# A change to a kernel

A Trainium2 kernel in raw Bass. Each change is traced through the code before it is run; then its result is given, and at the end why.

## The inputs

From the reference program:

~~~python
kernel_name = 'mk_xattn_ffn_d1_seqx_r4_c53b2c'
~~~

The reference program's inputs, by name, type and shape:

~~~text
x: float32 [4, 512, 512]
ctx_512: float32 [4, 512, 128]
L0_xattn_Wq: float32 [128, 128]
L0_xattn_Wk: float32 [128, 128]
L0_xattn_gamma_raw: float32 []
L0_ffn_w_gate: float32 [2048, 512]
L0_ffn_w_up: float32 [2048, 512]
L0_ffn_w_down: float32 [512, 2048]
~~~

## The kernel

This version passes the check below. Parts that the changes do not touch are left out, as marked.

~~~python
from contextlib import ExitStack
import concourse.bass as bass
from concourse import mybir
P = 128
F32 = mybir.dt.float32
BF16 = mybir.dt.bfloat16
I32 = mybir.dt.int32
I16 = mybir.dt.int16
I8 = mybir.dt.int8
U8 = mybir.dt.uint8
ALU = mybir.AluOpType
ACT = mybir.ActivationFunctionType
AX = mybir.AxisListType
BIG = 3.0e38
HEADS, TOP_K_RATIO = 4, 0.3
LN_EPS, RMS_EPS, Q_EPS = 1e-5, 1e-6, 1e-5
def build(nc, x, ctx_h, Wq, Wk, gamma_raw, w_gate, w_up, w_down, out):
    B, N, D = x.shape
    DM = ctx_h.shape[2]
    F = w_gate.shape[0]
    NT = N // P
    KD = D // P
    KF = F // P
    HF = F // 2
    TILES = B * NT
    GROUP = 2048
    K_TOP = max(1, int(N * TOP_K_RATIO))
    SIM_SCALE = 1.0 / (float(DM // HEADS) ** 0.5 * HEADS)
    AIM = K_TOP - 4.5
    START_Z = 0.525
    STEPS = (1 / 170, 1 / 250, 1 / 250, 1 / 500)
    ROUNDS = 4
    ACT_LAST = (1, 2, 3)
    BISECTIONS = 300
    WARM = 11
    assert NT == 4 and DM == P and F == 2048 and N == D == 512
    with ExitStack() as stack:
        def sb(name, shape, dt=F32):
            return stack.enter_context(nc.sbuf_tensor(name, shape, dt))
        def ps(name, shape, dt=F32):
            return stack.enter_context(nc.psum_tensor(name, shape, dt))
        def sem(name):
            return stack.enter_context(nc.semaphore(name))
        X = sb("X", [P, B, NT, D])
        C = sb("C", [P, B, NT, DM])
        WgT = sb("WgT", [P, F // P, KD, P], BF16)
        WuT = sb("WuT", [P, F // P, KD, P], BF16)
        WdT = sb("WdT", [P, KF, D], BF16)
        identf = sb("identf", [P, P])
        onesf = sb("onesf", [P, P])
        wqk = sb("wqk", [P, 2, DM])
        M = sb("M", [P, DM])
# ... lines 53 to 60 left out
        STAGE = [S0, S1, S0]
        QUANT = [WdT[:, :, :].rearrange("p k d -> p (k d)").rearrange("p (g s f) -> p g s f", g=4, s=2)]
# ... lines 63 to 66 left out
        hq = S1b[:, 0:2 * F].rearrange("p (a f) -> p a f", a=2)
        hqT = S1b[:, 2 * F:4 * F].rearrange("p (a k m) -> p a k m", a=2, k=KF)
        sg = sb("sg", [P, 2, HF])
        junk_h = sb("junk_h", [P, F], I8)
        junk_c = sb("junk_c", [P, NT, N], I8)
        junk_x = sb("junk_x", [P, 2, N], I8)
        junk_w = [d_[:, :, :, :].rearrange("p a k d -> p (a k d)").rearrange("p (g f) -> p g f", g=4)
                  for d_ in (WuT, WuT)]
        junk_w.append(WdT[:, :, :].rearrange("p k d -> p (k d)").rearrange("p (g f) -> p g f", g=4))
        hT = sb("hT", [P, N])
        GT = sb("GT", [P, N])
        ROWS = [sb(f"rows{k}", [P, NT, N]) for k in range(2)]
        SIG = sb("sig", [P, NT, N])
# ... lines 80 to 92 left out
        flag = sb("flag", [P, 2])
        brk = sb("brk", [P, 7, NT])
        xs = sb("xs", [P, 9, NT])
        sumx, ssx, amx, var_x, rr, m_x, dx, amf, qsx = (xs[:, k, :] for k in range(9))
        gsc = sb("gsc", [P, 2, NT])
        usc = sb("usc", [P, 2, NT])
        su2 = sb("su2", [P, 2, NT])
        sud = sb("sud", [P, 2, NT])
        hfl = sb("hfl", [P, 2, NT])
        ssh = sb("ssh", [P, 4])
        amh = sb("amh", [P, 4])
        amc = sb("amc", [P, 4])
        aml = sb("aml", [P, 1])
        qh = sb("qh", [P, 4])
        dh = sb("dh", [P, 4])
        hsc = sb("hsc", [P, 6])
        G = ps("G", [P, HF])
        U = ps("U", [P, HF])
        DN = ps("DN", [P, 512])
        AT = ps("AT", [P, 512])
        SIM = ps("SIM", [P, 512])
        TR = ps("TR", [P, 512])
        def at_bank(a, j):
            return (TR, AT, SIM, TR if a else DN)[j]
        place_t = place[:, :].unsqueeze(1).to_broadcast([P, NT, 8])
        def rounds_to(a):
            return ROUNDS * a + sum(k < a for k in ACT_LAST)
        def down_bank(i):
            return (DN, AT, SIM, TR)[i % NT] if i >= TILES - NT else DN
        def sim_bank(a, j):
            if a == 0:
                return (SIM[:, :], TR[:, :], U[:, 0:512], U[:, 512:1024])[j]
            if a == 1:
                return (G[:, 0:512], G[:, 512:1024], U[:, 0:512], U[:, 512:1024])[j]
            return SIM[:, :]
        s_small = sem("s_small")
        s_ctx = sem("s_ctx")
        s_ctx2 = [sem(f"s_ctx2_{k}") for k in range(2)]
        s_xin = [sem(f"s_xin{k}") for k in range(B)]
        s_win = [[sem(f"s_win{w}_{g}") for g in range(4)] for w in range(3)]
        s_const = sem("s_const")
        s_wabs_act = sem("s_wabs_act")
# ... lines 135 to 161 left out
        w_ready = sem("w_ready")
        aT_psum = sem("aT_psum")
        x1_ready = sem("x1_ready")
        xc_ready = sem("xc_ready")
        ssx_ready = sem("ssx_ready")
        qsx_ready = sem("qsx_ready")
        xcoef = sem("xcoef")
        xi_ready = sem("xi_ready")
        qx_ready = sem("qx_ready")
        xqT_ready = [sem(f"xqT_ready{k}") for k in range(NT)]
        g_psum = sem("g_psum")
        u_psum = sem("u_psum")
        silu_done = sem("silu_done")
        mul_done = sem("mul_done")
        ssh_ready = sem("ssh_ready")
        qh_ready = sem("qh_ready")
        hi_ready = sem("hi_ready")
        hq_ready = sem("hq_ready")
        hcoef = sem("hcoef")
        hqT_ready = [sem(f"hqT_ready{k}") for k in range(2)]
        hq_last = sem("hq_last")
        hqT_last = [sem(f"hqT_last{k}") for k in range(2)]
        down_psum = sem("down_psum")
        final_done = sem("final_done")
        s_out = sem("s_out")
        ABS_ACT = ((1,), (0, 1, 2, 3), (0, 1, 2, 3))
        n_act = [sum(len(ABS_ACT[v]) for v in range(w + 1)) for w in range(3)]
        n_dve = [4 * (w + 1) - n_act[w] for w in range(3)]
        W_ORDER = [(0, 1, 2, 3), (0, 1, 2, 3), (0, 1, 2, 3)]
        block = stack.enter_context(nc.Block())
        def w_turn(w, g):
            return 4 * w + W_ORDER[w].index(g)
        @block.sync
        def _(sp):
            sp.dma_start(C[:, 0], ctx_h[0].rearrange("(t p) d -> p t d", p=P)).then_inc(s_ctx, 16)
            sp.dma_start(wqk[:, 0, :], Wq).then_inc(s_small, 16)
            sp.dma_start(wqk[:, 1, :], Wk).then_inc(s_small, 16)
            sp.dma_start(gam[:, 0:1], gamma_raw.to_broadcast([P, 1])).then_inc(s_small, 16)
            def w_load(w, src, g):
                if w < 2:
                    sp.dma_start(STAGE[w][:, g * GROUP:(g + 1) * GROUP].rearrange("p (c d) -> p c d", d=D),
                                 src[g * 512:(g + 1) * 512, :].rearrange("(c p) d -> p c d", p=P)
                                 ).then_inc(s_win[w][g], 16)
                else:
                    sp.wait_ge(s_wq, w_turn(0, g) + 1)
                    sp.dma_start(S0[:, g * GROUP:(g + 1) * GROUP], src[g * P:(g + 1) * P, :]).then_inc(s_win[2][g], 16)
            def x_load(b):
                sp.dma_start(X[:, b], x[b].rearrange("(t p) d -> p t d", p=P)).then_inc(s_xin[b], 16)
            def c_load(k, b0, b1):
                sp.dma_start(C[:, b0:b1], ctx_h[b0:b1].rearrange("b (t p) d -> p b t d", p=P)).then_inc(s_ctx2[k], 16)
            def w_transpose(w, g):
                sp.wait_ge(s_wq, w_turn(w, g) + 1)
                if w == 0:
                    sp.dma_start_transpose(WgT[:, 4 * g:4 * g + 4].rearrange("p c k m -> p (c k) m"),
                                           QUANT[0][:, g].rearrange("p s f -> p (s f)")).then_inc(s_wt[0][g], 16)
                    return
                for s in range(2):
                    if w == 1:
                        o = WuT[:, 4 * g + 2 * s:4 * g + 2 * s + 2].rearrange("p c k m -> p (c k) m")
                    else:
                        o = WdT[:, 8 * s:8 * s + 8, g * P:(g + 1) * P]
                    sp.dma_start_transpose(o, QUANT[w][:, g, s, :]).then_inc(s_wt[w][g], 16)
            def xq(a, *js):
                for j in js:
                    sp.wait_ge(qx_ready, NT * a + j + 1)
                    if a:
                        sp.wait_ge(u_psum, 2 * (NT * (a - 1) + j + 1))
                    sp.dma_start_transpose(xqT[:, j], qx[:, j, :]).then_inc(xqT_ready[j], 16)
            def hT_rows(i):
                sp.wait_ge(hq_ready, i + 1)
                if i >= 2:
                    sp.wait_ge(down_psum, i - 1)
                sp.dma_start_transpose(hqT[:, i % 2], hq[:, i % 2, :]).then_inc(hqT_ready[i % 2], 16)
            def hT_last(hs):
                i = TILES - 1
                sp.wait_ge(hq_last, hs + 1)
                sp.wait_ge(down_psum, i - 1)
                sp.dma_start_transpose(hqT[:, i % 2, hs * KF // 2:(hs + 1) * KF // 2, :],
                                       hq[:, i % 2, hs * HF:(hs + 1) * HF]).then_inc(hqT_last[hs], 16)
            def store(i):
                sp.wait_ge(final_done, i + 1)
                b, t = divmod(i, NT)
                sp.dma_start(out[b, t * P:(t + 1) * P, :], X[:, b, t, :]).then_inc(s_out, 16)
            w_load(0, w_gate, 0); w_load(0, w_gate, 1); w_load(0, w_gate, 2); w_load(0, w_gate, 3)
            w_load(1, w_up, 0); c_load(0, 1, 2); c_load(1, 2, 4); x_load(0); w_load(1, w_up, 1)
            w_load(1, w_up, 2); w_load(1, w_up, 3); w_transpose(0, 0); w_transpose(0, 1); w_load(2, w_down, 0)
            w_load(2, w_down, 1); x_load(1); x_load(2); w_transpose(0, 2); w_load(2, w_down, 2)
            w_load(2, w_down, 3); w_transpose(0, 3); w_transpose(1, 0); w_transpose(1, 1); x_load(3); xq(0, 0)
            w_transpose(1, 2); w_transpose(1, 3); xq(0, 1); xq(0, 2); w_transpose(2, 0); w_transpose(2, 1)
            w_transpose(2, 2); xq(0, 3); w_transpose(2, 3); hT_rows(0); hT_rows(1); xq(1, 0); xq(1, 1); xq(1, 2)
            store(0); xq(1, 3); hT_rows(2); hT_rows(3); hT_rows(4); hT_rows(5); store(1); xq(2, 0); xq(2, 1)
            xq(2, 2); xq(2, 3); hT_rows(6); hT_rows(7); store(2); store(3); store(4); hT_rows(8); store(5)
            hT_rows(9); xq(3, 0); xq(3, 1); xq(3, 2); hT_rows(10); hT_rows(11); xq(3, 3); store(6); store(7)
            store(8); store(9); store(10); hT_rows(12); hT_rows(13); hT_rows(14); hT_last(0); hT_last(1)
            store(11); store(12); store(13); store(14); store(15)
            sp.wait_ge(s_out, 16 * TILES)
        @block.tensor
        def _(pe):
            def pre(a):
                if a in (1, 2):
                    pe.wait_ge(s_ctx2[a - 1], 16)
                if a >= 2:
                    pe.wait_ge(x1_ready, NT * (a - 1))
                for j in range(NT):
                    last = nc.tensor.transpose(AT[:, j * P:(j + 1) * P], C[:, a, j, :], identf[:, :])
                last.then_inc(ctxT_psum, 1)
            def pre_g(a):
                pe.wait_ge(hT_ready, a + 1)
                nc.tensor.matmul(AT[:, :], M[:, :], hT[:, :], start=True, stop=True).then_inc(gt_psum, 1)
            def sims(a, *js):
                for j in js:
                    if j == 0:
                        pe.wait_ge(GT_ready, a + 1)
                    if a == 1 and j >= 2:
                        pe.wait_ge(sim_ready, j + 1)
                    if a >= 2:
                        pe.wait_ge(sim_ready, NT * a + j)
                    if a >= 2 and j == 0:
                        pe.wait_ge(x1_ready, NT * (a - 1) - 1)
                    nc.tensor.matmul(sim_bank(a, j), GT[:, j * P:(j + 1) * P], hT[:, :],
                                     start=True, stop=True).then_inc(sim_psum, 1)
            def a_transposes(a, *js):
                pe.wait_ge(a_ready, NT * a + NT)
                for j in js:
                    if j == 1 and a + 1 < B:
                        pe.wait_ge(GT_ready, a + 2)
                    if j == 0:
                        pe.wait_ge(x1_ready, NT * a) if a else pe.wait_ge(sim_ready, 2)
                    if j == 1 and a:
                        pe.wait_ge(x1_ready, NT * a - 2)
                    if j == 2:
                        pe.wait_ge(sim_ready, NT * min(a + 2, B) if a else 1)
                    if j == 3:
                        pe.wait_ge(x1_ready, NT * a + 1) if a else pe.wait_ge(s_wscale, 2)
                    for s in range(NT):
                        last = nc.tensor.transpose(at_bank(a, j)[:, s * P:(s + 1) * P], SIG[:, s, j * P:(j + 1) * P],
                                                   identf[:, :])
                    last.then_inc(aT_psum, 1)
            def miss_total(a):
                pe.wait_ge(miss_ready, a + 1)
                pe.wait_ge(GT_ready, min(a + 2, B))
                if a:
                    pe.wait_ge(x1_ready, NT * a - 2)
                nc.tensor.matmul(AT[:, 0:NT], onesf[:, :], miss[:, :], start=True, stop=True).then_inc(flag_psum, 1)
            def warm(n, w):
                pe.wait_ge(qx_ready, 1) if w else pe.wait_ge(xc_ready, 1)
                pe.wait_ge(sim_ready, 2 * NT)
                for k in range(n):
                    nc.tensor.matmul(U[:, 0:P], onesf[:, :], onesf[:, :], start=True, stop=True)
            def gate(u):
                i, hs = divmod(u, 2)
                b, t = divmod(i, NT)
                if hs == 0:
                    pe.wait_ge(xqT_ready[t], 16 * (b + 1))
                if i == 0:
                    pe.wait_ge(s_wt[0][2 * hs], 16)
                    pe.wait_ge(s_wt[0][2 * hs + 1], 16)
                pe.wait_ge(silu_done, u) if u else pe.wait_ge(sim_ready, NT + 2)
                for c in range(2):
                    n = 2 * hs + c
                    for k in range(KD):
                        last = nc.tensor.matmul(G[:, c * 512:(c + 1) * 512], xqT[:, t, k, :],
                                                WgT[:, 4 * n:4 * n + 4, k, :], start=(k == 0), stop=(k == KD - 1))
                last.then_inc(g_psum, 1)
            def up(u):
                i, hs = divmod(u, 2)
                t = i % NT
                pe.wait_ge(mul_done, u) if u else pe.wait_ge(sim_ready, 2 * NT)
                if i == 0:
                    pe.wait_ge(s_wt[1][2 * hs], 32)
                    pe.wait_ge(s_wt[1][2 * hs + 1], 32)
                for c in range(2):
                    n = 2 * hs + c
                    for k in range(KD):
                        last = nc.tensor.matmul(U[:, c * 512:(c + 1) * 512], xqT[:, t, k, :],
                                                WuT[:, 4 * n:4 * n + 4, k, :], start=(k == 0), stop=(k == KD - 1))
                last.then_inc(u_psum, 1)
            def down(i, hs):
                if i == TILES - 1:
                    pe.wait_ge(hqT_last[hs], 16)
                elif hs == 0:
                    pe.wait_ge(hqT_ready[i % 2], 16 * (i // 2 + 1))
                if hs == 0:
                    if i == 0:
                        for g in range(4):
                            pe.wait_ge(s_wt[2][g], 32)
                        pe.wait_ge(s_wscale, 3)
                    elif i <= TILES - NT:
                        pe.wait_ge(final_done, i)
                    else:
                        pe.wait_ge(x1_ready, NT * B)
                for k in range(hs * KF // 2, (hs + 1) * KF // 2):
                    last = nc.tensor.matmul(down_bank(i)[:, :], hqT[:, i % 2, k, :], WdT[:, k, :],
                                            start=(k == 0), stop=(k == KF - 1))
                if hs == 1:
                    last.then_inc(down_psum, 1)
            def w_total(w):
                pe.wait_ge(s_wabs_act, n_act[w])
                pe.wait_ge(s_wabs_dve, n_dve[w])
                if w:
                    pe.wait_ge(s_wscale, w)
                if w == 2:
                    pe.wait_ge(x1_ready, NT)
                nc.tensor.matmul(DN[:, 0:4], onesf[:, :], wsum[:, w, :], start=True, stop=True).then_inc(s_wtot, 1)
            pe.wait_ge(s_const, 1)
            for k in range(WARM):
                nc.tensor.matmul(G[:, 0:P], onesf[:, :], onesf[:, :], start=True, stop=True)
            pe.wait_ge(s_const, 5)
            pe.wait_ge(s_small, 48)
            nc.tensor.matmul(DN[:, 0:DM], wqk[:, 0, :], wqk[:, 1, :], start=True, stop=True).then_inc(s_m, 1)
            pe.wait_ge(s_ctx, 16)
            pe.wait_ge(s_msb, 1)
# ... lines 374 to 377 left out
            a_transposes(1, 0); up(1); a_transposes(1, 1); gate(2); a_transposes(1, 2); a_transposes(1, 3); up(2)
            gate(3); up(3); pre(3); gate(4); up(4); gate(5); up(5); down(0, 0); gate(6); up(6); down(0, 1)
            gate(7); up(7); pre_g(3); gate(8); sims(3, 0); miss_total(2); sims(3, 1); up(8); sims(3, 2); gate(9)
            down(1, 0); down(1, 1); sims(3, 3); up(9); gate(10); up(10); gate(11); up(11); a_transposes(2, 0)
            a_transposes(2, 1); a_transposes(2, 2); down(2, 0); down(2, 1); gate(12); up(12); a_transposes(2, 3)
            gate(13); up(13); down(3, 0); down(3, 1); gate(14); up(14); down(4, 0); down(4, 1); gate(15); up(15)
            down(5, 0); down(5, 1); gate(16); up(16); gate(17); up(17); gate(18); up(18); gate(19); miss_total(3)
            down(6, 0); up(19); down(6, 1); gate(20); up(20); down(7, 0); down(7, 1); gate(21); a_transposes(3, 0)
            a_transposes(3, 1); up(21); a_transposes(3, 2); a_transposes(3, 3); gate(22); up(22); down(8, 0)
            down(8, 1); gate(23); up(23); down(9, 0); gate(24); up(24); gate(25); up(25); down(9, 1); gate(26)
            up(26); gate(27); up(27); gate(28); up(28); gate(29); down(10, 0); down(10, 1); gate(30); up(29)
            gate(31); down(11, 0); down(11, 1); up(30); down(12, 0); down(12, 1); up(31); down(13, 0); down(13, 1)
            down(14, 0); down(14, 1); down(15, 0); down(15, 1)
        @block.scalar
        def _(act):
            A = nc.scalar.activation
            def evac_hT(a):
                act.wait_ge(ctxT_psum, a + 1)
                if a:
                    act.wait_ge(sim_psum, NT * a)
                A(hT[:, :], AT[:, :], ACT.Copy).then_inc(hT_ready, 1)
            def evac_GT(a):
                act.wait_ge(gt_psum, a + 1)
                A(GT[:, :], AT[:, :], ACT.Copy).then_inc(GT_ready, 1)
            def sims(a, *js):
                for j in js:
                    act.wait_ge(sim_psum, NT * a + j + 1)
                    if a >= 2 and j == 0:
                        act.wait_ge(xi_ready, NT * (a - 1))
                    A(ROWS[a % 2][:, j, :], sim_bank(a, j), ACT.Copy).then_inc(sim_ready, 1)
            def tanhs(a, *js):
                for j in js:
                    act.wait_ge(sim_ready, NT * a + j + 1)
                    if a and j == 0:
                        act.wait_ge(aT_psum, NT * a)
                        act.wait_ge(w_ready, NT * a)
                    A(SIG[:, j, :], ROWS[a % 2][:, j, :], ACT.Tanh, scale=0.5).then_inc(tanh_ready, 1)
            def counts(a, r, p):
                act.wait_ge(thr_act, 2 * (rounds_to(a) + r) + p + 1)
                if a and r == 0:
                    act.wait_ge(cnt_act, NT * rounds_to(a))
                    if a - 1 in ACT_LAST:
                        act.wait_ge(miss_ready, a)
                for j in (2 * p, 2 * p + 1):
                    A(junk_c[:, j, :].bitcast(U8) if r == ROUNDS else junk_c[:, j, :], ROWS[a % 2][:, j, :], ACT.Sign, bias=nthr[:, j:j + 1],
                      accum_out=cs[:, j:j + 1]).then_inc(cnt_act, 1)
            def centre(a, *js):
                for j in js:
                    act.wait_ge(x1_ready, NT * a + j + 1)
                    A(ROWS[a % 2][:, j, :], X[:, a, j, :], ACT.Identity, bias=sumx[:, j:j + 1],
                      scale=-float(D)).then_inc(xc_ready, 1)
            def x_squares(a, *js):
                for j in js:
                    act.wait_ge(x1_ready, NT * a + j + 1)
                    if NT * a + j >= 2:
                        act.wait_ge(ssx_ready, NT * a + j - 1)
                    A(junk_x[:, j % 2, :], X[:, a, j, :], ACT.Square, bias=sumx[:, j:j + 1], scale=-float(D),
                      accum_out=ssx[:, j:j + 1]).then_inc(ssx_ready, 1)
            def silu(u):
                i, hs = divmod(u, 2)
                b, t = divmod(i, NT)
                if u % (2 * NT) == 0:
                    act.wait_ge(xcoef, b + 1)
                act.wait_ge(g_psum, u + 1)
                if u >= 2:
                    act.wait_ge(mul_done, u - 1)
                A(sg[:, u % 2, :], G[:, :], ACT.Silu, scale=gsc[:, b % 2, t:t + 1]).then_inc(silu_done, 1)
            def squares(i):
                act.wait_ge(mul_done, 2 * i + 2)
                if i:
                    act.wait_ge(ssh_ready, i)
                if i >= 4:
                    act.wait_ge(hcoef, i - 3)
                A(junk_h[:, :], h[:, i % 2, :], ACT.Square, accum_out=ssh[:, i % 4:i % 4 + 1]).then_inc(ssh_ready, 1)
            def w_abs(w, *groups):
                for g in groups:
                    act.wait_ge(s_win[w][g], 16)
                    if w:
                        act.wait_ge(s_wabs_act, n_act[w - 1])
                    if w == 2:
                        act.wait_ge(s_wt[0][g], 16)
                    A(junk_w[w][:, g, :], STAGE[w][:, g * GROUP:(g + 1) * GROUP], ACT.Abs,
                      accum_out=wsum[:, w, g:g + 1]).then_inc(s_wabs_act, 1)
            def w_round(w, *groups):
                for g in groups:
                    act.wait_ge(s_wscale, w + 1)
                    A(QUANT[w][:, g].bitcast(I16),
                      STAGE[w][:, g * GROUP:(g + 1) * GROUP].rearrange("p (s f) -> p s f", s=2),
                      ACT.Copy, scale=ws[:, w:w + 1]).then_inc(s_wi, 1)
# ... lines 467 to 497 left out
        def _(dve):
            V = nc.vector
            def sim_stats(a, *js):
                for j in js:
                    dve.wait_ge(sim_ready, NT * a + j + 1)
                    V.bn_stats(bns[:, j, :], ROWS[a % 2][:, j, 0:N // 2])
                dve.drain()
                for j in js:
                    last = V.bn_aggr(mvs[:, j, :], bns[:, j, :])
                last.then_inc(simstat, 1)
            def x_stats(a, *js):
                if js[0] == 0:
                    dve.wait_ge(s_xin[a], 16)
                for j in js:
                    V.bn_stats(bnx[:, j, :], X[:, a, j, :])
                dve.drain()
                for j in js:
                    last = V.bn_aggr(mvx[:, j, :], bnx[:, j, :])
                last.then_inc(xstat, 1)
            def rank_signs(a, j):
                dve.wait_ge(cnt_act, NT * (rounds_to(a) + ROUNDS) + j + 1)
                V.scalar_tensor_tensor(mask[:, :], junk_c[:, j, :].bitcast(U8), -BIG, ROWS[a % 2][:, j, :],
                                       ALU.mult, ALU.add)
                dve.drain()
                V.max(m8[:, j, :], mask[:, :])
                dve.drain()
# ... lines 524 to 536 left out
            def note_misses(a):
                if a in ACT_LAST:
# ... lines 539 to 543 left out
                    V.scalar_tensor_tensor(miss[:, :], miss[:, :], 16.0, c_fin, ALU.is_gt,
                                           ALU.max).then_inc(miss_ready, 1)
                    return
                V.tensor_scalar(off, c_fin, AIM, None, ALU.subtract)
# ... lines 548 to 551 left out
            def threshold(a):
                V.tensor_tensor(pick[:, :, :], place_t, off.unsqueeze(2).to_broadcast([P, NT, 8]), ALU.is_equal)
                dve.drain()
                V.tensor_tensor(pick[:, :, :], pick[:, :, :], m8[:, :, :], ALU.mult)
                dve.drain()
                V.tensor_reduce(thr, pick[:, :, :], AX.X, ALU.add)
                dve.drain()
            def masked(a, *js):
                for j in js:
                    dve.wait_ge(sig_ready, NT * a + j + 1)
                    V.scalar_tensor_tensor(SIG[:, j, :], ROWS[a % 2][:, j, :], thr[:, j:j + 1], SIG[:, j, :],
                                           ALU.is_ge, ALU.mult).then_inc(a_ready, 1)
            def x1(a, *js):
                for j in js:
                    dve.wait_ge(w_ready, NT * a + j + 1)
                    dve.wait_ge(aT_psum, NT * a + j + 1)
                    V.scalar_tensor_tensor(X[:, a, j, :], at_bank(a, j)[:, :], 1.0, X[:, a, j, :], ALU.mult, ALU.add,
                                           accum_out=sumx[:, j:j + 1]).then_inc(x1_ready, 1)
            def x_absmax(a, *js):
                for j in js:
                    dve.wait_ge(xc_ready, NT * a + j + 1)
                    V.tensor_reduce(amx[:, j:j + 1], ROWS[a % 2][:, j, :], AX.X, ALU.max, apply_absolute_value=True)
            def x_scale(a, *js):
                c = slice(js[0], js[-1] + 1)
                dve.drain()
                V.tensor_scalar(amf[:, c], amx[:, c], D * Q_EPS * (LN_EPS * RMS_EPS) ** 0.5, 1.0 / 127.0,
                                ALU.max, ALU.mult)
                dve.drain()
                V.reciprocal(qsx[:, c], amf[:, c]).then_inc(qsx_ready, len(js))
            def x_cast(a, *js):
                c = slice(js[0], js[-1] + 1)
                dve.wait_ge(xi_ready, NT * a + js[-1] + 1)
                V.tensor_copy(qx[:, c, :], qx[:, c, :].bitcast(I16)).then_inc(qx_ready, len(js))
            def general_path(a):
                dve.wait_ge(flag_psum, a + 1)
                V.tensor_reduce(flag[0:1, 0:1], AT[0:1, 0:NT], AX.X, ALU.add)
                dve.drain()
                missed = dve.value_load(flag[0:1, 0:1].bitcast(I32))
                lo, hi, mid, c, up, dl, dr = (brk[:, k, :] for k in range(7))
                rows = ROWS[a % 2]
                with dve.If(missed != 0):
                    V.tensor_reduce(lo, rows[:, :, :], AX.X, ALU.min)
                    V.tensor_reduce(hi, rows[:, :, :], AX.X, ALU.max)
                    V.tensor_reduce(dl, rows[:, :, :], AX.X, ALU.max, apply_absolute_value=True)
                    dve.drain()
                    V.tensor_scalar(dl, dl, 1e-6, 1e-37, ALU.mult, ALU.add)
# ... lines 598 to 615 left out
                    for j in range(NT):
# ... lines 617 to 620 left out
                        dve.drain()
                        V.max(m8[:, j, :], mask[:, :])
                        dve.drain()
                    V.tensor_scalar(off, c_fin, float(K_TOP - 8), float(K_TOP - 1), ALU.max, ALU.min)
                    dve.drain()
                    V.tensor_scalar(off, off, AIM, None, ALU.subtract)
# ... lines 627 to 630 left out
                    dve.drain()
                    V.tensor_reduce(thr, pick[:, :, :], AX.X, ALU.add)
                    dve.drain()
            def mul(u):
                i, hs = divmod(u, 2)
                dve.wait_ge(silu_done, u + 1)
                dve.wait_ge(u_psum, u + 1)
                if hs == 0 and i >= 2:
                    dve.wait_ge(hi_ready, i - 1)
                    dve.wait_ge(ssh_ready, i - 1)
                V.tensor_tensor(h[:, i % 2, hs * HF:(hs + 1) * HF], U[:, :], sg[:, u % 2, :],
                                ALU.mult).then_inc(mul_done, 1)
            def h_absmax(i):
                dve.wait_ge(mul_done, 2 * i + 2)
                V.tensor_reduce(amh[:, i % 4:i % 4 + 1], h[:, i % 2, :], AX.X, ALU.max, apply_absolute_value=True)
            def last_absmax(hs):
                i = TILES - 1
                dve.wait_ge(mul_done, 2 * i + hs + 1)
                V.tensor_reduce(amh[:, i % 4:i % 4 + 1] if hs == 0 else aml[:, 0:1],
                                h[:, i % 2, hs * HF:(hs + 1) * HF], AX.X, ALU.max, apply_absolute_value=True)
            def last_scale():
                i, c = TILES - 1, slice((TILES - 1) % 4, (TILES - 1) % 4 + 1)
                dve.wait_ge(hcoef, i - 3)
                dve.drain()
                V.scalar_tensor_tensor(amh[:, c], amh[:, c], aml[:, 0:1], hfl[:, (B - 1) % 2, NT - 1:NT],
                                       ALU.max, ALU.max)
                dve.drain()
                V.tensor_scalar(amc[:, c], amh[:, c], 1.0 / 127.0, None, ALU.mult)
                dve.drain()
                V.reciprocal(qh[:, c], amc[:, c]).then_inc(qh_ready, 1)
            def last_round(hs):
                i, f = TILES - 1, slice(hs * HF, (hs + 1) * HF)
                dve.drain()
                if hs == 0:
                    dve.wait_ge(hqT_ready[i % 2], 16 * (i // 2))
                V.tensor_scalar(hq[:, i % 2, f].bitcast(I16), h[:, i % 2, f], qh[:, i % 4:i % 4 + 1], 1.0,
                                ALU.mult, ALU.mult)
                dve.drain()
                V.tensor_copy(hq[:, i % 2, f], hq[:, i % 2, f].bitcast(I16)).then_inc(hq_last, 1)
            def h_floor(a):
                dve.wait_ge(xcoef, a + 1)
                V.reciprocal(hfl[:, a % 2, :], hfl[:, a % 2, :])
            def h_scale(i):
                b, t = divmod(i, NT)
                c = slice(i % 4, i % 4 + 1)
                if i >= 4:
                    dve.wait_ge(hcoef, i - 3)
                    dve.wait_ge(hi_ready, i - 3)
                dve.drain()
                V.tensor_scalar(amc[:, c], amh[:, c], hfl[:, b % 2, t:t + 1], 1.0 / 127.0, ALU.max, ALU.mult)
                dve.drain()
                V.reciprocal(qh[:, c], amc[:, c]).then_inc(qh_ready, 1)
            def h_cast(i):
                dve.wait_ge(hi_ready, i + 1)
                V.tensor_copy(hq[:, i % 2, :], hq[:, i % 2, :].bitcast(I16)).then_inc(hq_ready, 1)
            def final(i):
                b, t = divmod(i, NT)
                dve.wait_ge(down_psum, i + 1)
                dve.wait_ge(hcoef, i + 1)
                V.scalar_tensor_tensor(X[:, b, t, :], down_bank(i)[:, :], dh[:, i % 4:i % 4 + 1], X[:, b, t, :],
                                       ALU.mult, ALU.add).then_inc(final_done, 1)
            def w_scale(w):
                dve.wait_ge(s_wtot, w + 1)
                V.tensor_reduce(wm[:, w:w + 1], DN[:, 0:4], AX.X, ALU.add)
                dve.drain()
                V.tensor_scalar(wm[:, w:w + 1], wm[:, w:w + 1], 1.0 / (F * D), Q_EPS, ALU.mult, ALU.max)
                dve.drain()
                V.reciprocal(ws[:, w:w + 1], wm[:, w:w + 1]).then_inc(s_wscale, 1)
            def w_abs(w, *groups):
                for g in groups:
                    dve.wait_ge(s_win[w][g], 16)
                    V.tensor_reduce(wsum[:, w, g:g + 1], STAGE[w][:, g * GROUP:(g + 1) * GROUP], AX.X, ALU.add,
                                    apply_absolute_value=True).then_inc(s_wabs_dve, 1)
            def w_quant(w, *groups):
                for g in groups:
# ... lines 706 to 709 left out
                    if w == 0:
# ... lines 711 to 713 left out
                        dve.drain()
                    else:
                        dve.wait_ge(s_wi, n - 3)
                    V.tensor_scalar(q, q.bitcast(I16), 1.0, -1.0, ALU.min, ALU.max).then_inc(s_wq, 1)
            w_abs(0, 0); sim_stats(0, 0, 1); sim_stats(0, 2, 3); w_abs(0, 2); w_abs(0, 3); w_scale(0)
            w_quant(0, 0); x_stats(0, 0, 1); x_stats(0, 2, 3); w_quant(0, 1); rank(0, 0); rank(0, 1); rank(0, 2)
# ... lines 720 to 724 left out
            rank(1, 3); w_quant(1, 2); w_quant(1, 3); note_misses(1); threshold(1); x_cast(0, 1); general_path(1)
            masked(1, 0); x_cast(0, 2); x_cast(0, 3); masked(1, 1); masked(1, 2); w_scale(2); masked(1, 3); mul(0)
            sim_stats(2, 0, 1); x1(1, 0); w_quant(2, 0); mul(1); sim_stats(2, 2, 3); h_absmax(0); x1(1, 1)
            w_quant(2, 1); h_floor(0); h_scale(0); mul(2); x1(1, 2); w_quant(2, 2); w_quant(2, 3); x1(1, 3)
            h_cast(0); x_absmax(1, 0); mul(3); x_absmax(1, 1); h_absmax(1); h_scale(1); x_stats(2, 0, 1); mul(4)
            h_cast(1); x_stats(2, 2, 3); x_absmax(1, 2); x_absmax(1, 3); mul(5); x_scale(1, 0, 1, 2, 3)
            h_absmax(2); h_scale(2); mul(6); x_cast(1, 0, 1); x_cast(1, 2, 3); rank(2, 0); rank(2, 1); rank(2, 2)
            rank(2, 3); note_misses(2); mul(7); threshold(2); sim_stats(3, 0, 1); final(0); h_absmax(3)
            h_scale(3); h_cast(2); mul(8); general_path(2); masked(2, 0); masked(2, 1); sim_stats(3, 2, 3); mul(9)
            final(1); masked(2, 2); masked(2, 3); mul(10); h_absmax(4); h_floor(1); mul(11); x1(2, 0); x1(2, 1)
            h_cast(3); h_scale(4); h_absmax(5); h_scale(5); x_stats(3, 0, 1); x1(2, 2); mul(12); x1(2, 3)
            final(2); h_cast(4); mul(13); h_cast(5); x_stats(3, 2, 3); final(3); h_absmax(6); x_absmax(2, 0)
            x_absmax(2, 1); x_absmax(2, 2); x_absmax(2, 3); x_scale(2, 0, 1, 2, 3); mul(14); rank(3, 0)
            h_scale(6); final(4); x_cast(2, 0, 1); x_cast(2, 2, 3); rank(3, 1); mul(15); rank(3, 2); h_absmax(7)
            h_scale(7); mul(16); h_cast(6); rank(3, 3); mul(17); final(5); note_misses(3); h_absmax(8); mul(18)
            h_cast(7); threshold(3); general_path(3); mul(19); h_floor(2); masked(3, 0); final(6); masked(3, 1)
            masked(3, 2); h_scale(8); h_absmax(9); masked(3, 3); mul(20); final(7); h_cast(8); x1(3, 0); x1(3, 1)
            h_scale(9); mul(21); x1(3, 2); x1(3, 3); x_absmax(3, 0); x_absmax(3, 1); x_absmax(3, 2); h_cast(9)
            x_absmax(3, 3); x_scale(3, 0, 1, 2, 3); mul(22); x_cast(3, 0, 1); final(8); h_absmax(10); h_scale(10)
            mul(23); mul(24); h_absmax(11); h_cast(10); x_cast(3, 2, 3); mul(25); h_scale(11); h_absmax(12)
            h_floor(3); mul(26); final(9); h_cast(11); h_scale(12); mul(27); mul(28); h_absmax(13); h_cast(12)
            final(10); mul(29); h_scale(13); h_absmax(14); h_scale(14); final(11); h_cast(13); h_cast(14); mul(30)
            last_absmax(0); mul(31); last_absmax(1); last_scale(); last_round(0); last_round(1); final(12)
            final(13); final(14); final(15)
        @block.gpsimd
        def _(pool):
            G_ = nc.gpsimd
            rsq, root = (halfc[:, k:k + 1] for k in range(2))
            def bc(col, n):
                return col.to_broadcast([P, n])
            G_.memset(onesf[:, :], 1.0).then_inc(s_const, 1)
            G_.memset(identf[:, :], 0.0)
            for k, v in enumerate((-0.5, 0.5)):
                G_.memset(halfc[:, k:k + 1], v)
            for k in range(8):
                G_.memset(place[:, k:k + 1], 3.5 - k)
# ... lines 761 to 768 left out
            def sigmoids(a, *js):
                for j in js:
                    pool.wait_ge(tanh_ready, NT * a + j + 1)
                    G_.tensor_scalar(SIG[:, j, :], SIG[:, j, :], gam[:, 2:3], gam[:, 2:3],
                                     ALU.mult, ALU.add).then_inc(sig_ready, 1)
            def first_threshold(a, p):
                js = slice(2 * p, 2 * p + 2)
                pool.wait_ge(simstat, 2 * a + p + 1)
                if a - 1 in ACT_LAST:
                    pool.wait_ge(miss_ready, a)
                G_.tensor_tensor(sd[:, js], mvs[:, js, 1], bc(root, 2), ALU.pow)
                pool.drain()
                G_.tensor_scalar(ptmp[:, js], sd[:, js], -START_Z, 0.0, ALU.mult, ALU.add)
                pool.drain()
                G_.tensor_tensor(nthr[:, js], ptmp[:, js], mvs[:, js, 0], ALU.subtract).then_inc(thr_act, 1)
            def update(a, r, p):
                js = slice(2 * p, 2 * p + 2)
                pool.wait_ge(cnt_act, NT * (rounds_to(a) + r) + 2 * p + 2)
                g = STEPS[r] / 2
# ... lines 788 to 790 left out
                pool.drain()
                last = G_.tensor_tensor(nthr[:, js], nthr[:, js], ptmp[:, js], ALU.subtract)
                if r < ROUNDS - 1 or a in ACT_LAST:
                    last.then_inc(thr_act, 1)
                else:
                    pool.drain()
                    G_.tensor_scalar(thr_t[:, js], nthr[:, js], -1.0, 0.0, ALU.mult, ALU.add).then_inc(thr_dve, 1)
            def ln_coef(a):
                pool.wait_ge(xstat, 2 * a + 2)
                G_.tensor_scalar(lnc[:, 3, :], mvx[:, :, 1], LN_EPS, 1.0, ALU.add, ALU.mult)
                pool.drain()
                G_.tensor_tensor(lnc[:, 0, :], lnc[:, 3, :], bc(rsq, NT), ALU.pow)
                pool.drain()
                G_.tensor_scalar(lnc[:, 1, :], lnc[:, 0, :], gam[:, 3:4], 1.0, ALU.mult, ALU.add)
                G_.tensor_scalar(lnc[:, 3, :], lnc[:, 0, :], gam[:, 4:5], 0.0, ALU.mult, ALU.add)
                pool.drain()
                G_.tensor_tensor(lnc[:, 2, :], lnc[:, 3, :], mvx[:, :, 0], ALU.mult)
                pool.drain()
            def lnx(a, *js):
                for j in js:
                    G_.tensor_scalar(X[:, a, j, :], X[:, a, j, :], lnc[:, 1, j:j + 1], lnc[:, 2, j:j + 1],
                                     ALU.mult, ALU.add)
            def add_a(a, *js):
                pool.drain()
                for j in js:
                    pool.wait_ge(a_ready, NT * a + j + 1)
                    G_.tensor_tensor(X[:, a, j, :], X[:, a, j, :], SIG[:, j, :], ALU.add).then_inc(w_ready, 1)
# ... lines 818 to 835 left out
            def x_round(a, *js):
                for j in js:
                    pool.wait_ge(qsx_ready, NT * a + j + 1)
                    if a:
                        pool.wait_ge(xqT_ready[j], 16 * a)
                    G_.tensor_scalar(qx[:, j, :].bitcast(I16), ROWS[a % 2][:, j, :], qsx[:, j:j + 1], -1.0,
                                     ALU.mult, ALU.mult).then_inc(xi_ready, 1)
            def d_coef(b):
                pool.wait_ge(xcoef, b + 1)
                pool.wait_ge(s_wscale, 3)
                G_.tensor_scalar(sud[:, b % 2, :], usc[:, b % 2, :], wm[:, 2:3], float(F) ** 0.5, ALU.mult, ALU.mult)
                pool.drain()
            def h_coef(i, n):
# ... lines 849 to 860 left out
                if i + n > 4:
                    pool.wait_ge(final_done, i + n - 4)
                G_.tensor_tensor(dh[:, c], r, m, ALU.mult).then_inc(hcoef, n)
            def h_round(i):
                pool.wait_ge(qh_ready, i + 1)
                if i >= 2:
                    pool.wait_ge(hqT_ready[i % 2], 16 * (i // 2))
                G_.tensor_scalar(hq[:, i % 2, :].bitcast(I16), h[:, i % 2, :], qh[:, i % 4:i % 4 + 1], 1.0,
                                 ALU.mult, ALU.mult).then_inc(hi_ready, 1)
# ... lines 870 to 891 left out
_INS = ["x", "ctx_512", "L0_xattn_Wq", "L0_xattn_Wk", "L0_xattn_gamma_raw", "L0_ffn_w_gate", "L0_ffn_w_up",
        "L0_ffn_w_down"]
def kernel(**inputs):
# ... lines 895 to 900 left out
    for name in _INS:
# ... lines 902 to 905 left out
        args.append(nc.dram_tensor(f"in_{name}", a.shape, _mybir.dt.from_np(a.dtype), kind="ExternalInput").ap())
    shape = arrays["in_x"].shape
    args.append(nc.dram_tensor("out_0", shape, _mybir.dt.float32, kind="ExternalOutput").ap())
# ... lines 909 to 912 left out
~~~

## The check

Each version is built for the chip and then run in the instruction-level simulator with its race detector on. The run must end, and the outputs must be finite and agree with the reference within bounds. A version can fail by a data race, a semaphore race, a deadlock, NaN or inf, wrong values, a read of memory that it has not written, or a refusal by the build. The simulator fills memory that was never written with NaN and refuses most reads of bytes that still belong to an earlier tile. The race detector takes semaphore waits and drains, with what follows from them, as order. Queue order serves between TensorE's matmuls and transposes, except in the row-tile case below; on another engine it does not order a compute instruction's write after an earlier compute instruction's read, whatever the distance. It also counts as data races, when nothing orders them, two engines on one PSUM bank and 32-partition quadrant, reads included; two matmuls from different row tiles of one tiling mode into one bank and quadrant; and two Pool instructions in which different Q7 cores both read or both write the same 16 partitions, the cores being counted from each operand's start partition. A wait on an engine's compute instruction covers its earlier compute instructions. Most reads of SBUF or PSUM bytes last written under another tensor's name are refused, padding included.

## Change 1, to the kernel above

~~~diff
--- before.py
+++ after.py
@@ -102,7 +102,7 @@
         ssh = sb("ssh", [P, 4])
         amh = sb("amh", [P, 4])
         amc = sb("amc", [P, 4])
-        aml = sb("aml", [P, 1])
+        aml = sb("aml", [P, 4])
         qh = sb("qh", [P, 4])
         dh = sb("dh", [P, 4])
         hsc = sb("hsc", [P, 6])
@@ -119,6 +119,8 @@
             return ROUNDS * a + sum(k < a for k in ACT_LAST)
         def down_bank(i):
             return (DN, AT, SIM, TR)[i % NT] if i >= TILES - NT else DN
+        def last_bank(c):
+            return (TR[:, 0:D // 2], G[:, 0:D // 2])[c]
         def sim_bank(a, j):
             if a == 0:
                 return (SIM[:, :], TR[:, :], U[:, 0:512], U[:, 512:1024])[j]
@@ -171,6 +173,7 @@
         xqT_ready = [sem(f"xqT_ready{k}") for k in range(NT)]
         g_psum = sem("g_psum")
         u_psum = sem("u_psum")
+        u_first = sem("u_first")
         silu_done = sem("silu_done")
         mul_done = sem("mul_done")
         ssh_ready = sem("ssh_ready")
@@ -183,6 +186,8 @@
         hqT_last = [sem(f"hqT_last{k}") for k in range(2)]
         down_psum = sem("down_psum")
         final_done = sem("final_done")
+        down_half = sem("down_half")
+        final_half = sem("final_half")
         s_out = sem("s_out")
         ABS_ACT = ((1,), (0, 1, 2, 3), (0, 1, 2, 3))
         n_act = [sum(len(ABS_ACT[v]) for v in range(w + 1)) for w in range(3)]
@@ -242,6 +247,10 @@
                 sp.wait_ge(final_done, i + 1)
                 b, t = divmod(i, NT)
                 sp.dma_start(out[b, t * P:(t + 1) * P, :], X[:, b, t, :]).then_inc(s_out, 16)
+            def store_last(c):
+                sp.wait_ge(final_half, c + 1)
+                f = slice(c * D // 2, (c + 1) * D // 2)
+                sp.dma_start(out[B - 1, N - P:N, f], X[:, B - 1, NT - 1, f]).then_inc(s_out, 16)
             w_load(0, w_gate, 0); w_load(0, w_gate, 1); w_load(0, w_gate, 2); w_load(0, w_gate, 3)
             w_load(1, w_up, 0); c_load(0, 1, 2); c_load(1, 2, 4); x_load(0); w_load(1, w_up, 1)
             w_load(1, w_up, 2); w_load(1, w_up, 3); w_transpose(0, 0); w_transpose(0, 1); w_load(2, w_down, 0)
@@ -253,8 +262,8 @@
             xq(2, 2); xq(2, 3); hT_rows(6); hT_rows(7); store(2); store(3); store(4); hT_rows(8); store(5)
             hT_rows(9); xq(3, 0); xq(3, 1); xq(3, 2); hT_rows(10); hT_rows(11); xq(3, 3); store(6); store(7)
             store(8); store(9); store(10); hT_rows(12); hT_rows(13); hT_rows(14); hT_last(0); hT_last(1)
-            store(11); store(12); store(13); store(14); store(15)
-            sp.wait_ge(s_out, 16 * TILES)
+            store(11); store(12); store(13); store(14); store_last(0); store_last(1)
+            sp.wait_ge(s_out, 16 * (TILES + 1))
         @block.tensor
         def _(pe):
             def pre(a):
@@ -335,11 +344,11 @@
                     for k in range(KD):
                         last = nc.tensor.matmul(U[:, c * 512:(c + 1) * 512], xqT[:, t, k, :],
                                                 WuT[:, 4 * n:4 * n + 4, k, :], start=(k == 0), stop=(k == KD - 1))
+                    if u == 2 * TILES - 1 and c == 0:
+                        last.then_inc(u_first, 1)
                 last.then_inc(u_psum, 1)
             def down(i, hs):
-                if i == TILES - 1:
-                    pe.wait_ge(hqT_last[hs], 16)
-                elif hs == 0:
+                if hs == 0:
                     pe.wait_ge(hqT_ready[i % 2], 16 * (i // 2 + 1))
                 if hs == 0:
                     if i == 0:
@@ -355,6 +364,16 @@
                                             start=(k == 0), stop=(k == KF - 1))
                 if hs == 1:
                     last.then_inc(down_psum, 1)
+            def down_last(c):
+                i = TILES - 1
+                pe.wait_ge(silu_done, 2 * TILES) if c else pe.wait_ge(x1_ready, NT * B)
+                for k in range(KF):
+                    if c == 0 and k in (0, KF // 2):
+                        pe.wait_ge(hqT_last[k // (KF // 2)], 16)
+                    last = nc.tensor.matmul(last_bank(c), hqT[:, i % 2, k, :],
+                                            WdT[:, k, c * D // 2:(c + 1) * D // 2],
+                                            start=(k == 0), stop=(k == KF - 1))
+                last.then_inc(down_half, 1)
             def w_total(w):
                 pe.wait_ge(s_wabs_act, n_act[w])
                 pe.wait_ge(s_wabs_dve, n_dve[w])
@@ -387,7 +406,7 @@
             down(8, 1); gate(23); up(23); down(9, 0); gate(24); up(24); gate(25); up(25); down(9, 1); gate(26)
             up(26); gate(27); up(27); gate(28); up(28); gate(29); down(10, 0); down(10, 1); gate(30); up(29)
             gate(31); down(11, 0); down(11, 1); up(30); down(12, 0); down(12, 1); up(31); down(13, 0); down(13, 1)
-            down(14, 0); down(14, 1); down(15, 0); down(15, 1)
+            down(14, 0); down(14, 1); down_last(0); down_last(1)
         @block.scalar
         def _(act):
             A = nc.scalar.activation
@@ -643,17 +662,29 @@
             def h_absmax(i):
                 dve.wait_ge(mul_done, 2 * i + 2)
                 V.tensor_reduce(amh[:, i % 4:i % 4 + 1], h[:, i % 2, :], AX.X, ALU.max, apply_absolute_value=True)
-            def last_absmax(hs):
+            def last_mul(c):
+                i, u = TILES - 1, 2 * TILES - 1
+                if c == 0:
+                    dve.wait_ge(silu_done, u + 1)
+                    dve.wait_ge(u_first, 1)
+                else:
+                    dve.wait_ge(u_psum, u + 1)
+                m = V.tensor_tensor(h[:, i % 2, HF + c * 512:HF + (c + 1) * 512], U[:, c * 512:(c + 1) * 512],
+                                    sg[:, u % 2, c * 512:(c + 1) * 512], ALU.mult)
+                if c == 1:
+                    m.then_inc(mul_done, 1)
+            def last_absmax(q):
                 i = TILES - 1
-                dve.wait_ge(mul_done, 2 * i + hs + 1)
-                V.tensor_reduce(amh[:, i % 4:i % 4 + 1] if hs == 0 else aml[:, 0:1],
-                                h[:, i % 2, hs * HF:(hs + 1) * HF], AX.X, ALU.max, apply_absolute_value=True)
+                f = (slice(0, HF), slice(HF, HF + 512), slice(HF + 512, F))[q]
+                dve.drain()
+                V.tensor_reduce(aml[:, q:q + 1], h[:, i % 2, f], AX.X, ALU.max, apply_absolute_value=True)
+            def last_floor():
+                V.tensor_copy(aml[:, 3:4], hfl[:, (B - 1) % 2, NT - 1:NT])
             def last_scale():
                 i, c = TILES - 1, slice((TILES - 1) % 4, (TILES - 1) % 4 + 1)
                 dve.wait_ge(hcoef, i - 3)
                 dve.drain()
-                V.scalar_tensor_tensor(amh[:, c], amh[:, c], aml[:, 0:1], hfl[:, (B - 1) % 2, NT - 1:NT],
-                                       ALU.max, ALU.max)
+                V.tensor_reduce(amh[:, c], aml[:, :], AX.X, ALU.max)
                 dve.drain()
                 V.tensor_scalar(amc[:, c], amh[:, c], 1.0 / 127.0, None, ALU.mult)
                 dve.drain()
@@ -689,6 +720,13 @@
                 dve.wait_ge(hcoef, i + 1)
                 V.scalar_tensor_tensor(X[:, b, t, :], down_bank(i)[:, :], dh[:, i % 4:i % 4 + 1], X[:, b, t, :],
                                        ALU.mult, ALU.add).then_inc(final_done, 1)
+            def final_last(c):
+                i, f = TILES - 1, slice(c * D // 2, (c + 1) * D // 2)
+                dve.wait_ge(down_half, c + 1)
+                if c == 0:
+                    dve.wait_ge(hcoef, i + 1)
+                V.scalar_tensor_tensor(X[:, B - 1, NT - 1, f], last_bank(c), dh[:, i % 4:i % 4 + 1],
+                                       X[:, B - 1, NT - 1, f], ALU.mult, ALU.add).then_inc(final_half, 1)
             def w_scale(w):
                 dve.wait_ge(s_wtot, w + 1)
                 V.tensor_reduce(wm[:, w:w + 1], DN[:, 0:4], AX.X, ALU.add)
@@ -743,9 +781,9 @@
             x_absmax(3, 3); x_scale(3, 0, 1, 2, 3); mul(22); x_cast(3, 0, 1); final(8); h_absmax(10); h_scale(10)
             mul(23); mul(24); h_absmax(11); h_cast(10); x_cast(3, 2, 3); mul(25); h_scale(11); h_absmax(12)
             h_floor(3); mul(26); final(9); h_cast(11); h_scale(12); mul(27); mul(28); h_absmax(13); h_cast(12)
-            final(10); mul(29); h_scale(13); h_absmax(14); h_scale(14); final(11); h_cast(13); h_cast(14); mul(30)
-            last_absmax(0); mul(31); last_absmax(1); last_scale(); last_round(0); last_round(1); final(12)
-            final(13); final(14); final(15)
+            final(10); mul(29); h_scale(13); h_absmax(14); h_scale(14); final(11); h_cast(13); h_cast(14); mul(30); last_floor()
+            last_absmax(0); last_mul(0); last_absmax(1); last_mul(1); last_absmax(2); last_scale(); last_round(0); last_round(1); final(12)
+            final(13); final(14); final_last(0); final_last(1)
         @block.gpsimd
         def _(pool):
             G_ = nc.gpsimd
~~~

### Trace

1. Hunks, in diff order.
 - `aml` goes from [P,1] to [P,4], which adds 12 bytes per partition.
 - New `last_bank(c)`: `TR[:, 0:256]` for c=0, `G[:, 0:256]` for c=1.
 - New semaphores `u_first`, `down_half`, `final_half`.
 - SP: `store_last(c)` stores 256 columns of tile 15; `store(15)` is removed; the final wait becomes 16*17.
 - `up(31)` increments `u_first` after its c=0 group.
 - `down` loses its tile-15 branch; `down_last(c)` replaces `down(15, 0/1)` and counts on `down_half`.
 - DVE: `mul(31)` becomes `last_mul(0)`, `last_mul(1)`; `last_absmax` takes q=0..2 behind a drain; `last_floor` copies hfl into `aml[:, 3:4]`; `last_scale` reduces `aml`.
 - `final(15)` becomes `final_last(0)`, `final_last(1)`.

2. PSUM layout. G and U are [P,1024] fp32, 4096 bytes or two banks each. DN, AT, SIM and TR are one bank each, so all eight banks are used and U's halves lie in separate banks. Does `last_mul(0)` collide with PE? It reads `U[:, 0:512]` while `up(31)` may still be writing `U[:, 512:1024]`. These are two banks, and the Trainium skill's PSUM page confines collisions to one bank and quadrant. The read itself follows `dve.wait_ge(u_first, 1)`, which the matmul c=0, k=3 increments. The TensorE page says matmuls complete in program order, so k=0..2 are in as well. `then_inc` is placed on `last` before the c=1 loop rebinds it, so `u_psum` still gets exactly one increment per `up` and reaches 32.

3. Overwrite of U. `up(31)` waits `mul_done >= 31`, which `mul(30)`, the 31st increment, supplies. `mul(30)` precedes every `last_*` call in the DVE list, so there is no cycle. `last_mul(0)` waits `silu_done >= 32`; silu(31) needs `g_psum >= 32` and `mul_done >= 30`. `gate(31)` stands before `up(31)` on PE. The ACT call list is left out but the diff does not touch it, and the removed `mul(31)` made the same wait.

4. `mul_done` total. `last_mul(0)` adds nothing, `last_mul(1)` adds one, so the count ends at 32. `squares(15)` waits 2*15+2 = 32, and a wait on a DVE instruction covers the earlier `last_mul(0)`. Could ACT read half-written h? No: 32 arrives only from `last_mul(1)`.

5. h slot 1 (15 % 2 = 1). Previous readers are tile 13's: `h_round(13)` on Pool, `squares(13)` on ACT, `h_absmax(13)` on DVE. `mul(30)` waits `hi_ready >= 14` and `ssh_ready >= 14`, earlier in this queue than `last_mul`. For the DVE read, `h_scale(13)` drains after `h_absmax(13)`. Closed.

6. `last_absmax(q)` lost its `mul_done` wait. q=0 reads `h[:, 1, 0:1024]` written by `mul(30)`; `dve.drain()` stands between. q=1 reads 1024:1536 after `last_mul(0)` and a drain. q=2 reads 1536:2048 after `last_mul(1)` and a drain. The three slices cover F = 2048 exactly.

7. Is any column of `aml` unwritten? Columns 0, 1, 2 come from the three reductions. Column 3 comes from `last_floor`, which reads `hfl[:, 1, 3:4]`. That value is from `h_floor(3)`, and `h_scale(12)` drains between the reciprocal and the copy. `last_scale` drains before reading all four columns. The result is max(three absolute maxima, floor), the same number as the old `scalar_tensor_tensor`. The [P,4] to [P,1] reduction along X is a legal DVE form. Writing `amh[:, 3:4]` follows its last DVE reader `h_scale(11)` by many drains. `amc` column 3 is still behind `wait_ge(hcoef, 12)`. Lines of `h_coef` are left out; its printed final wait for tile 15 is at most `final_done >= 12`.

8. `hq` and the transposes. `last_round` is unchanged; `last_round(0)` waits `hqT_ready[1] >= 112`, and tiles 1,3,...,13 give 7*16 = 112. `hT_last(hs)` waits `down_psum >= 14`, met by `down(13, 1)`. With `down(15)` gone, `down_psum` ends at 15, and its largest remaining printed wait is `final(14)`'s 15.

9. `down_last(0)`. It waits `x1_ready >= 16`; the last reader of TR is `x1(3,3)`, since `at_bank(3,3)` is TR, and that is increment 16. At k=0 it waits `hqT_last[0] >= 16`, at k=8 `hqT_last[1] >= 16`; each receives one transpose of 16. `down_last(1)` has no hqT wait: does it read early? It follows on the same PE queue, whose stream has already passed both waits. Shapes: lhsT [128,128], rhs `WdT[:, k, 0:256]` or `256:512`, output [128,256] fp32, 1024 bytes inside one bank.

10. `down_last(1)` writes G bank 0. The last reader is silu(31), and `pe.wait_ge(silu_done, 2 * TILES)` is 32, exactly its increment. gate(31)'s earlier writes are TensorE's own. No gate follows. Accumulation: the first `start` clears TR's bank, the second G's, so neither group disturbs the other; k=0 starts, k=15 stops, and 16 terms are summed in both.

11. `final_last`. c=0 waits `down_half >= 1` and reads TR while PE fills G: different banks. c=1 waits 2 and reads G after all 16 of its matmuls. `hcoef >= 16` is waited once, at c=0; c=1 is behind it in DVE's stream, so `dh[:, 3:4]` is ready for both. Is X still being read by ACT (`centre(3,3)`, `x_squares(3,3)`)? The removed `final(15)` relied on `hcoef >= 16`. The printed part of that chain: those reads signal `xc_ready` and `ssx_ready`; x_absmax waits `xc_ready >= 16` on DVE, and `xcoef >= 4`, taken by `h_floor(3)`, comes from x_coef, which is left out. The diff alters neither. X slices 0:256 and 256:512 are disjoint. Each instruction has one PSUM input, which VectorE permits.

12. `store_last(0)` waits `final_half >= 1` and reads `X[:, 3, 3, 0:256]` while `final_last(1)` may write 256:512: disjoint bytes. `store_last(1)` waits 2. Destinations `out[3, 384:512, f]` are disjoint halves. `s_out`: 15 + 2 = 17 DMAs, 272 = 16*17, so the closing wait is met only by all of them. `final_done` ends at 15; the printed waits need at most 15, from `store(14)`.

13. Progress at the tail: mul(30), last_mul(0), last_mul(1), last_round, hT_last, down_last, final_last, store_last. SP reaches `hT_last` before `store(11)` to `store(14)` and `store_last`, and `final(12..14)` depend on downs 12 to 14, which PE issues before `down_last`. No wait points backwards.

14. Weighing: no fault was found. The riskiest new access is `down_last(1)` into G, closed by `pe.wait_ge(silu_done, 2 * TILES)`; next is the early read of U's first bank, closed by `u_first` and the bank split. The forecast is that the check passes; what remains uncertain lies in the left-out `h_coef` and `x_coef` lines.

Verdict before the run: it passes the check (chance of passing: 92 in 100).

### Result

The version passed the check. It also gave the right result on a Trainium2 chip.

## Why change 1 passed

A near version failed with a data race:

~~~text
PsumBankConflict: PSUM bank conflict (core 0): DVE READ(TR) and the earlier PE WRITE(TR) both use PSUM bank 7, partitions 0-31, and nothing orders them: the earlier instruction is PE instruction #919 and engine DVE is only synchronized with PE instructions through #903.
Prior Instruction I-1370 :  PE Matmult out=[dt.float32@TR_set+256:[[512, 128], [1, 256]]] in=[dt.bfloat16@WdT_set+7936:[[8192, 128], [1, 256]], dt.bfloat16@S1_set+16256:[[16384, 128], [1, 128]]] start_tensor_calc=False stop_tensor_calc=True tile_size=(128, 128) tile_position=(0, 0)  update:S[down_half]++1
[cut]
~~~

From that version to this one:

~~~diff
--- before.py
+++ after.py
@@ -120,4 +120,6 @@
         def down_bank(i):
             return (DN, AT, SIM, TR)[i % NT] if i >= TILES - NT else DN
+        def last_bank(c):
+            return (TR[:, 0:D // 2], G[:, 0:D // 2])[c]
         def sim_bank(a, j):
             if a == 0:
@@ -365,10 +367,9 @@
             def down_last(c):
                 i = TILES - 1
-                if c == 0:
-                    pe.wait_ge(x1_ready, NT * B)
+                pe.wait_ge(silu_done, 2 * TILES) if c else pe.wait_ge(x1_ready, NT * B)
                 for k in range(KF):
                     if c == 0 and k in (0, KF // 2):
                         pe.wait_ge(hqT_last[k // (KF // 2)], 16)
-                    last = nc.tensor.matmul(down_bank(i)[:, c * D // 2:(c + 1) * D // 2], hqT[:, i % 2, k, :],
+                    last = nc.tensor.matmul(last_bank(c), hqT[:, i % 2, k, :],
                                             WdT[:, k, c * D // 2:(c + 1) * D // 2],
                                             start=(k == 0), stop=(k == KF - 1))
@@ -725,5 +726,5 @@
                 if c == 0:
                     dve.wait_ge(hcoef, i + 1)
-                V.scalar_tensor_tensor(X[:, B - 1, NT - 1, f], down_bank(i)[:, f], dh[:, i % 4:i % 4 + 1],
+                V.scalar_tensor_tensor(X[:, B - 1, NT - 1, f], last_bank(c), dh[:, i % 4:i % 4 + 1],
                                        X[:, B - 1, NT - 1, f], ALU.mult, ALU.add).then_inc(final_half, 1)
             def w_scale(w):
~~~

The easiest place to break is the overlap of `final_last(0)` on DVE with `down_last(1)` on PE. `final_last(0)` waits only `down_half` 1, so PE may still be in the 16 matmuls of the second half.

The near version put both halves in `down_bank(i)`, which for tile 15 is TR. Its message names PE #919, a write at `TR_set+256` that increments `down_half`, so the last matmul of half 1. DVE was synchronized only through #903, and 919 − 903 = 16 = KF, one half. The DVE instruction is not printed, but the read is likely that of `final_last(0)`.

The columns 0:256 and 256:512 are disjoint. The check and the skill's PSUM page both judge by bank and 32-partition quadrant, not by address, so disjoint columns do not help.

Here `last_bank` gives half 0 TR and half 1 the first bank of G, and both `down_last` and `final_last` use it. Moving into G brings a new hazard, silu(31) still reading it. `pe.wait_ge(silu_done, 2 * TILES)` closes that: silu(31) makes increment 32, and no `gate` follows. The read of `U[:, 0:512]` under `up(31)` is safe the same way: U's halves are two banks, and `u_first` orders the first.

The trace in hindsight. The forecast was right. Step 11 decided it ("reads TR while PE fills G: different banks"), with step 10 for the reuse of G and step 2 for U. Step 14 ranks the reuse of G as riskiest; the near run shows the sharing of TR by the two halves to be the fault that did occur, and step 11 covers it. Steps 3, 7 and 11 lean on the left-out ACT call list, `h_coef` and `x_coef`. The passing check settles those doubts for the simulator, and the chip run gave the right result.

To carry over. When a matmul output is split so that VectorE reads one half while TensorE writes the other, check that the halves lie in different PSUM banks or different 32-partition quadrants, and that the wait before writing the borrowed bank counts its last reader.
